# A change to a kernel

A Trainium2 kernel in Tile for eight cores. Each change is traced through the code before it is run; then its result is given, and at the end why.

## The reference

~~~python
import numpy as np
import jax
import jax.numpy as jnp
def _softmax(x, axis=-1):
    return jax.nn.softmax(x, axis=axis)
def _gelu(x):
    return jax.nn.gelu(x, approximate=True)
def _silu(x):
    return jax.nn.silu(x)
def _sigmoid(x):
    return jax.nn.sigmoid(x)
def _layernorm(x, axis=-1, eps=1e-05):
    m = jnp.mean(x, axis=axis, keepdims=True)
    v = jnp.var(x, axis=axis, keepdims=True)
    return (x - m) / jnp.sqrt(v + eps)
def _scatter_add(tgt, idx, src, axis=0):
    return tgt.at[idx].add(src)
def _segment_sum(src, seg, n):
    return jax.ops.segment_sum(src, seg, n)
kernel_name = 'mk_xattn_seq_d1_seqx_r4_669047'
def setup_float32(seed: int=0):
    np.random.seed(seed)
    _w = jnp.asarray
    def _rec_inputs():
        import jax
        import jax.numpy as jnp
        _rk = jax.random.key(0)
        x = -0.000719 + 1.001 * jax.random.normal(jax.random.fold_in(_rk, 1), (32, 256, 320), jnp.float32)
        _lenS = 256 - jax.random.randint(jax.random.fold_in(_rk, 7), (32,), 0, max(1, 256 // 4) + 1, jnp.int32)
        _lenS2 = 120 - jax.random.randint(jax.random.fold_in(_rk, 8), (32,), 0, max(1, 120 // 4) + 1, jnp.int32)
        _ctx_2048P = jax.random.normal(jax.random.fold_in(_rk, 11), (32, 16, 512), jnp.float32)
        _ctx_2048c = jax.random.dirichlet(jax.random.fold_in(_rk, 511), 0.3 * jnp.ones((16,), jnp.float32), (32, 120))
        _ctx_2048t = jnp.einsum('bsk,bkd->bsd', _ctx_2048c, _ctx_2048P)
        _ctx_2048t = _ctx_2048t * jax.lax.rsqrt(jnp.mean(jnp.square(_ctx_2048t)) + 1e-12) * 0.953939
        ctx_2048 = 0.00257118 + 0.99863 * (_ctx_2048t + 0.3 * jax.random.normal(jax.random.fold_in(_rk, 611), (32, 120, 512), jnp.float32))
        fside_S_0 = jax.random.uniform(jax.random.fold_in(_rk, 12), (256,), jnp.float32, 0.0, 0.999706)
        return (x, ctx_2048, fside_S_0)
    x, ctx_2048, fside_S_0 = _rec_inputs()
    def _L0_xattn_setup():
        import jax, jax.numpy as jnp
        import numpy as np
        HEADS = 20
        NUM_TOKENS = 4
        IP_SCALE = 1.0
        SEM_SCALE = 0.5
        RESCALE = 1.0
        EPS = 1e-12
        def _l2norm(x, axis=-1):
            n = jnp.sqrt(jnp.sum(x * x, axis=axis, keepdims=True))
            return x / jnp.maximum(n, EPS)
        key = jax.random.key(0)
        ks = jax.random.split(key, 10)
        B, S, C = (2, 256, 320)
        T, E = (81, 512)
        inp = {'hidden_states': jax.random.normal(ks[0], (B, S, C), jnp.float32), 'encoder_hidden_states': jax.random.normal(ks[1], (B, T, E), jnp.float32), 'spatial_mask': jax.random.uniform(ks[2], (S,), jnp.float32), 'W_q': jax.random.normal(ks[3], (C, C), jnp.float32) * C ** (-0.5), 'W_k': jax.random.normal(ks[4], (E, C), jnp.float32) * E ** (-0.5), 'W_v': jax.random.normal(ks[5], (E, C), jnp.float32) * E ** (-0.5), 'W_k_ip': jax.random.normal(ks[6], (E, C), jnp.float32) * E ** (-0.5), 'W_v_ip': jax.random.normal(ks[7], (E, C), jnp.float32) * E ** (-0.5), 'W_out': jax.random.normal(ks[8], (C, C), jnp.float32) * C ** (-0.5), 'b_out': jnp.zeros((C,), jnp.float32)}
        return inp
    _L0_xattn_all = _L0_xattn_setup()
    _L0_xattn_in = {k: v for k, v in _L0_xattn_all.items() if k in ('W_q', 'W_k', 'W_v', 'W_k_ip', 'W_v_ip', 'W_out', 'b_out')}
    del _L0_xattn_all
    return {'x': x, 'ctx_2048': ctx_2048, 'fside_S_0': fside_S_0, 'L0_xattn_W_q': _L0_xattn_in['W_q'], 'L0_xattn_W_k': _L0_xattn_in['W_k'], 'L0_xattn_W_v': _L0_xattn_in['W_v'], 'L0_xattn_W_k_ip': _L0_xattn_in['W_k_ip'], 'L0_xattn_W_v_ip': _L0_xattn_in['W_v_ip'], 'L0_xattn_W_out': _L0_xattn_in['W_out'], 'L0_xattn_b_out': _L0_xattn_in['b_out']}
def reference_float32(x, ctx_2048, fside_S_0, L0_xattn_W_q, L0_xattn_W_k, L0_xattn_W_v, L0_xattn_W_k_ip, L0_xattn_W_v_ip, L0_xattn_W_out, L0_xattn_b_out):
    import jax
    import jax.numpy as jnp
    def _L0_xattn_ref(hidden_states, encoder_hidden_states, spatial_mask, W_q, W_k, W_v, W_k_ip, W_v_ip, W_out, b_out):
        import jax, jax.numpy as jnp
        import numpy as np
        HEADS = 20
        NUM_TOKENS = 4
        IP_SCALE = 1.0
        SEM_SCALE = 0.5
        RESCALE = 1.0
        EPS = 1e-12
        def _l2norm(x, axis=-1):
            n = jnp.sqrt(jnp.sum(x * x, axis=axis, keepdims=True))
            return x / jnp.maximum(n, EPS)
        B, S, C = hidden_states.shape
        H = HEADS
        Dh = C // H
        attn_scale = Dh ** (-0.5)
        residual = hidden_states
        text_ehs = encoder_hidden_states[:, :-NUM_TOKENS]
        ip_ehs = encoder_hidden_states[:, -NUM_TOKENS:]
        def heads(x):
            return x.reshape(B, -1, H, Dh).transpose(0, 2, 1, 3)
        q = heads(hidden_states @ W_q)
        k_t = heads(text_ehs @ W_k)
        v_t = heads(text_ehs @ W_v)
        scores_t = jnp.einsum('bhsd,bhtd->bhst', q, k_t) * attn_scale
        probs_t = jax.nn.softmax(scores_t, axis=-1)
        text_out = jnp.einsum('bhst,bhtd->bhsd', probs_t, v_t)
        text_out = text_out.transpose(0, 2, 1, 3).reshape(B, S, C)
        k_ip = heads(ip_ehs @ W_k_ip)
        v_ip = heads(ip_ehs @ W_v_ip)
        attn_scores = jnp.einsum('bhsd,bhnd->bhsn', q, k_ip) * attn_scale
        qsem = jnp.einsum('bhst,bte->bhse', probs_t, text_ehs)
        qsem = _l2norm(qsem)
        ip_n = _l2norm(ip_ehs)
        sem = jnp.einsum('bhse,bne->bhsn', qsem, ip_n)
        sem = jax.lax.stop_gradient(sem)
        fused = attn_scores + SEM_SCALE * sem
        probs_ip = jax.nn.softmax(fused, axis=-1)
        probs_ip = probs_ip * spatial_mask[None, None, :, None]
        ip_out = jnp.einsum('bhsn,bhnd->bhsd', probs_ip, v_ip)
        ip_out = ip_out.transpose(0, 2, 1, 3).reshape(B, S, C)
        out = text_out + IP_SCALE * ip_out
        out = out @ W_out + b_out
        out = out + residual
        return out / RESCALE
    x = _L0_xattn_ref(x, ctx_2048, fside_S_0, L0_xattn_W_q, L0_xattn_W_k, L0_xattn_W_v, L0_xattn_W_k_ip, L0_xattn_W_v_ip, L0_xattn_W_out, L0_xattn_b_out)
    return x
_drawn_inputs = setup_float32
def setup_float32(seed=0):
    import zlib
    import numpy as np
    out = dict(_drawn_inputs(seed))
    spreads = {'L0_xattn_b_out': (0.0, 0.1)}
    factors = {}
    for name, (base, spread) in spreads.items():
        noise = np.random.default_rng([zlib.crc32(name.encode()), seed]).standard_normal(out[name].shape)
        drawn = base * np.exp(spread * noise) if base else spread * noise
        out[name] = jnp.asarray(drawn.astype(out[name].dtype))
    for name, factor in factors.items():
        out[name] = (out[name] * factor).astype(out[name].dtype)
    return out
def setup_inputs():
    return {k: jnp.asarray(v).astype(jnp.bfloat16) for k, v in setup_float32(0).items()}
def reference(**inputs):
    out = reference_float32(**{k: v.astype(jnp.float32) for k, v in inputs.items()})
    return jax.tree.map(lambda v: v.astype(jnp.bfloat16), out)
~~~

## The kernel

This version passes the check below.

~~~python
import numpy as np
import concourse.bass as bass
from concourse import mybir
from concourse.kernels.custom_comms.operand import get_peer_info
from concourse.libnrt import PhysicalAddress, logical_to_physical_core_id
AF = mybir.ActivationFunctionType
ALU = mybir.AluOpType
AX = mybir.AxisListType
BF = mybir.dt.bfloat16
F32 = mybir.dt.float32
NB, S, C, T, TX, E, H = 4, 256, 320, 120, 116, 512, 20
def input_shard_spec():
    c = ("core_a", "core_b", "hbm")
    return {"x": (c, None, None), "ctx_2048": (c, None, None)}
def _const_tables():
    p = np.arange(128)
    tab = np.zeros((128, 34), np.float32)
    for hl in range(8):
        tab[:, hl * 4 : 4 + hl * 4] = (p // 16 == hl)[:, None]
    tab[:, 32] = (p % 32) < 16
    tab[:, 33] = (p % 32) >= 16
    return tab
def kernel(tc, ins, outs):
    nc = tc.nc
    x, ctx, fs = ins["x"], ins["ctx_2048"], ins["fside_S_0"]
    wq, wk, wv = ins["L0_xattn_W_q"], ins["L0_xattn_W_k"], ins["L0_xattn_W_v"]
    wki, wvi = ins["L0_xattn_W_k_ip"], ins["L0_xattn_W_v_ip"]
    wo, bo = ins["L0_xattn_W_out"], ins["L0_xattn_b_out"]
    out = outs[0]
    tab_d = nc.inline_tensor(_const_tables(), name="tab")
    ET = mybir.EngineType
    LO, HI = float(2.0**-60), float(2.0**60)
    LS = float(2.0**8)
    with (
        tc.sbuf_pool(name="const", bufs=1) as cp,
        tc.sbuf_pool(name="pp", bufs=12) as ppool,
        tc.sbuf_pool(name="small", bufs=2) as sm,
        tc.psum_pool(name="psS", bufs=2) as psS,
        tc.psum_pool(name="psU", bufs=2) as psU,
        tc.psum_pool(name="psW", bufs=2) as psW,
    ):
        tab = cp.tile([128, 34], F32, name="tabs")
        hm = tab[:, 0:32]
        idn = cp.tile([128, 128], BF, name="idn")
        ones = cp.tile([128, 128], BF, name="ones")
        xs = cp.tile([128, 8, 384], BF, name="xs")
        ctxs = cp.tile([128, NB, E], BF, name="ctxs")
        Wq = cp.tile([128, 3, 384], BF, name="Wq")
        Wk = cp.tile([128, 4, 384], BF, name="Wk")
        Wv = cp.tile([128, 4, C], BF, name="Wv")
        Wki = cp.tile([128, 4, 384], BF, name="Wki")
        Wvi = cp.tile([128, 4, 384], BF, name="Wvi")
        Wo = cp.tile([128, 3, C], BF, name="Wo")
        Wpc = cp.tile([128, NB, C], BF, name="Wpc")
        bob = cp.tile([128, C], BF, name="bob")
        msk = cp.tile([128, 2], BF, name="msk")
        xT = cp.tile([128, NB, 3, S], BF, name="xT")
        qT = cp.tile([128, NB, 3, S], BF, name="qT")
        ctxT = cp.tile([128, NB, 4, T], BF, name="ctxT")
        kE = cp.tile([128, NB, 3, TX], BF, name="kE")
        kO = cp.tile([128, NB, 3, TX], BF, name="kO")
        G = cp.tile([128, NB, T], BF, name="G")
        V = cp.tile([128, NB, H, 21], BF, name="V")
        rnip = cp.tile([128, 16], F32, name="rnip")
        ipx = cp.tile([16, E], BF, name="ipx")
        ipT = cp.tile([128, 4, 16], BF, name="ipT")
        kipb = cp.tile([128, 3, NB, 32], BF, name="kipb")
        vipb = cp.tile([128, 3, NB, 80], BF, name="vipb")
        aip = cp.tile([128, NB, 2, 80], F32, name="aip")
        comb = [cp.tile([128, 2, 512], BF, name=f"comb{i}") for i in range(2)]
        res = cp.tile([128, 8, C], BF, name="res")
        gath = cp.tile([128, NB, 7, 2 * C], BF, name="gath")
        lnb = cp.tile([128, 1], F32, name="lnb")
        lnb2 = cp.tile([128, 1], F32, name="lnb2")
        rmx = cp.tile([128, 2, 2, H], F32, name="rmx")
        rmn = cp.tile([128, 2, 2, H], F32, name="rmn")
        good = cp.tile([128, 4 * H], BF, name="good")
        goodb = cp.tile([128, 4 * H], BF, name="goodb")
        flag = cp.tile([1, 1], F32, name="flag")
        flags = cp.tile([1, 8], F32, name="flags")
        fsum = cp.tile([1, 1], F32, name="fsum")
        fint = cp.tile([1, 1], mybir.dt.int32, name="fint")
        res2 = cp.tile([128, 8, C], BF, name="res2")
        gath2 = cp.tile([128, 7, 8 * C], BF, name="gath2")
        def kview(w):
            return w[:, :].rearrange("(k p) c -> p k c", p=128)
        def load_x(b, eng):
            eng.dma_start(
                out=xs[:, 2 * b : 2 * b + 2, 0:C],
                in_=x[b].rearrange("(st p) c -> p st c", p=128),
            )
        nc.scalar.dma_start(out=ctxs[0:T, 0, :], in_=ctx[0])
        load_x(0, nc.sync)
        nc.scalar.dma_start(out=Wk[:, :, 0:C], in_=kview(wk))
        nc.sync.dma_start(out=Wq[:, 0:2, 0:C], in_=kview(wq[0:256, :]))
        nc.sync.dma_start(out=Wq[0:64, 2, 0:C], in_=wq[256:320, :])
        nc.sync.dma_start(out=tab[:], in_=tab_d[:, :])
        nc.scalar.preload_act_table_set("natural_log_exp_and_others")
        warm = cp.tile([128, 512], BF, name="warm")
        nc.vector.memset(warm[:], 0.0)
        nc.gpsimd.memset(idn[:], 0.0)
        nc.gpsimd.affine_select(
            out=idn[:],
            in_=idn[:],
            compare_op=ALU.not_equal,
            fill=1.0,
            base=0,
            pattern=[[-1, 128]],
            channel_multiplier=1,
        )
        nc.vector.memset(xs[:, 0:2, C:384], 0.0)
        nc.vector.memset(Wk[:, :, C:384], 0.0)
        nc.gpsimd.memset(Wq[:, :, C:384], 0.0)
        nc.gpsimd.memset(Wq[64:128, 2, :], 0.0)
        nc.gpsimd.memset(xs[:, 2:8, C:384], 0.0)
        for b in range(NB):
            nc.sync.dma_start(out=ipx[4 * b : 4 * b + 4, :], in_=ctx[b, TX:T, :])
        nc.sync.dma_start(out=Wki[:, :, 0:C], in_=kview(wki))
        nc.sync.dma_start(out=Wvi[:, :, 0:C], in_=kview(wvi))
        nc.sync.dma_start(out=Wv[:], in_=kview(wv))
        nc.sync.dma_start(out=ctxs[0:T, 1, :], in_=ctx[1])
        load_x(1, nc.sync)
        nc.sync.dma_start(out=Wo[:, 0:2, :], in_=kview(wo[0:256, :]))
        nc.sync.dma_start(out=Wo[0:64, 2, :], in_=wo[256:320, :])
        nc.sync.dma_start(out=msk[:], in_=fs[:].rearrange("(st p) -> p st", p=128))
        for b in range(NB):
            nc.sync.dma_start(out=Wpc[80:81, b, :], in_=bo[:].unsqueeze(0))
        for b in (2, 3):
            nc.sync.dma_start(out=ctxs[0:T, b, :], in_=ctx[b])
            load_x(b, nc.sync)
        nc.gpsimd.memset(ones[:], 1.0)
        nc.gpsimd.memset(lnb[:], float(np.log(0.5)))
        nc.gpsimd.memset(lnb2[:], float(0.5 * np.log(LS)))
        nc.gpsimd.memset(Wki[:, :, C:384], 0.0)
        nc.gpsimd.memset(Wvi[:, :, C:384], 0.0)
        nc.gpsimd.memset(rmx[:], 1.0)
        nc.gpsimd.memset(rmn[:], 1.0)
        nc.gpsimd.memset(vipb[:], 0.0)
        nc.gpsimd.memset(V[:, :, :, 16:17], 1.0)
        for cb in comb:
            nc.gpsimd.memset(cb[:, :, 320:384], 0.0)
            nc.gpsimd.memset(cb[:, :, 464:465], 1.0)
        def wtile(shape, dt, name):
            return psW.tile(shape, dt, name=name, tag="W")
        def prep_ctxT(b):
            ct = wtile([128, 4, 128], BF, "ct")
            for k in range(4):
                nc.tensor.transpose(
                    ct[:, k, 0:T], ctxs[0:T, b, k * 128 : (k + 1) * 128], idn[0:T, 0:T]
                )
            yield
            nc.scalar.copy(ctxT[:, b, :, :], ct[:, :, 0:T])
        def prep_xT(b):
            xt = wtile([128, 3, S], BF, "xt")
            for k in range(3):
                for st in range(2):
                    nc.tensor.transpose(
                        xt[:, k, st * 128 : (st + 1) * 128],
                        xs[:, 2 * b + st, k * 128 : (k + 1) * 128],
                        idn[:],
                    )
            yield
            nc.vector.tensor_copy(xT[:, b, :, :], xt[:])
        def prep_q(b, js, eng="act"):
            qp = wtile([128, 2, S], F32, "qp")
            for i, j in enumerate(js):
                for k in range(3):
                    nc.tensor.matmul(
                        qp[:, i, :],
                        lhsT=Wq[:, k, j * 128 : (j + 1) * 128],
                        rhs=xT[:, b, k, :],
                        start=k == 0,
                        stop=k == 2,
                    )
            yield
            dst = qT[:, b, js[0] : js[-1] + 1, :]
            if eng == "act":
                nc.scalar.mul(dst, qp[:, 0 : len(js), :], 0.25)
            else:
                nc.vector.tensor_scalar(dst, qp[:, 0 : len(js), :], 0.25, None, op0=ALU.mult)
        def prep_kG(b, js=(0, 1, 2), withG=True, split=False):
            kp = wtile([128, 4, 128], F32, "kp")
            n = len(js)
            for i, j in enumerate(js):
                for k in range(4):
                    nc.tensor.matmul(
                        kp[:, i, 0:T],
                        lhsT=Wk[:, k, j * 128 : (j + 1) * 128],
                        rhs=ctxT[:, b, k, :],
                        start=k == 0,
                        stop=k == 3,
                    )
            if withG:
                for k in range(4):
                    nc.tensor.matmul(
                        kp[0:T, 3, 0:T],
                        lhsT=ctxT[:, b, k, :],
                        rhs=ctxT[:, b, k, :],
                        start=k == 0,
                        stop=k == 3,
                    )
            yield
            sj = slice(js[0], js[-1] + 1)
            nc.scalar.mul(kE[:, b, sj, :], kp[:, 0:n, 0:TX], tab[:, 32:33])
            if split:
                nc.vector.tensor_scalar(
                    kO[:, b, sj, :], kp[:, 0:n, 0:TX], tab[:, 33:34], None, op0=ALU.mult
                )
            else:
                nc.scalar.mul(kO[:, b, sj, :], kp[:, 0:n, 0:TX], tab[:, 33:34])
            if withG:
                nc.scalar.copy(G[0:TX, b, :], kp[0:TX, 3, 0:T])
        def prep_vc(b):
            nc.gpsimd.tensor_tensor(
                V[0:TX, b, :, 17:21],
                G[0:TX, b, TX:T].unsqueeze(1).to_broadcast([TX, H, 4]),
                rnip[0:TX, 4 * b : 4 * b + 4].unsqueeze(1).to_broadcast([TX, H, 4]),
                op=ALU.mult,
            )
            yield
        def prep_v(b):
            vp = wtile([128, 512], F32, "vp")
            for k in range(4):
                nc.tensor.matmul(
                    vp[0:TX, 0:C],
                    lhsT=ctxT[:, b, k, 0:TX],
                    rhs=Wv[:, k, :],
                    start=k == 0,
                    stop=k == 3,
                )
            yield
            nc.scalar.copy(
                V[0:TX, b, :, 0:16], vp[0:TX, 0:C].rearrange("p (h d) -> p h d", d=16)
            )
        def prep_rnip():
            junk = sm.tile([16, E], BF, name="junk", bufs=1)
            n2 = sm.tile([16, 1], F32, name="n2", bufs=1)
            nc.scalar.activation(junk[:], ipx[:], AF.Square, accum_out=n2[:])
            nc.vector.tensor_scalar(n2[:], n2[:], 1e-24, float(2.0**24), op0=ALU.max, op1=ALU.mult)
            nc.scalar.activation(n2[:], n2[:], AF.Ln)
            rn = sm.tile([16, 1], F32, name="rn", bufs=1)
            nc.scalar.activation(rn[:], n2[:], AF.Exp, bias=lnb[0:16], scale=-0.5)
            dg = sm.tile([16, 16], F32, name="dg", bufs=1)
            nc.vector.tensor_scalar(
                dg[:], idn[0:16, 0:16], rn[:, 0:1], float(2.0**12), op0=ALU.mult, op1=ALU.mult
            )
            on32 = sm.tile([16, 128], F32, name="on32", bufs=1)
            nc.gpsimd.memset(on32[:], 1.0)
            rp = wtile([128, 512], F32, "rp")
            nc.tensor.matmul(rp[:, 0:16], lhsT=on32[:], rhs=dg[:], start=True, stop=True)
            yield
            nc.vector.tensor_copy(rnip[:], rp[:, 0:16])
        def prep_ipT():
            it = wtile([128, 4, 16], BF, "it")
            for k in range(4):
                nc.tensor.transpose(
                    it[:, k, :], ipx[:, k * 128 : (k + 1) * 128], idn[0:16, 0:16]
                )
            yield
            nc.vector.tensor_copy(ipT[:], it[:])
        def prep_ip(which):
            W = (Wki, Wvi)[which]
            ip = wtile([128, 512], F32, "ip")
            for j in range(3):
                for k in range(4):
                    nc.tensor.matmul(
                        ip[:, j * 16 : (j + 1) * 16],
                        lhsT=W[:, k, j * 128 : (j + 1) * 128],
                        rhs=ipT[:, k, :],
                        start=k == 0,
                        stop=k == 3,
                    )
            yield
            for j in range(3):
                nh = 8 if j < 2 else 4
                dst = (
                    kipb[:, j, :, 0 : 4 * nh]
                    if which == 0
                    else vipb[:, j, :, 32 * j : 32 * j + 4 * nh]
                )
                nc.vector.tensor_tensor(
                    dst.rearrange("p b (h n) -> p b h n", n=4),
                    ip[:, j * 16 : (j + 1) * 16]
                    .rearrange("p (b n) -> p b n", n=4)
                    .unsqueeze(2)
                    .to_broadcast([128, NB, nh, 4]),
                    hm[:, 0 : 4 * nh]
                    .rearrange("p (h n) -> p h n", n=4)
                    .unsqueeze(1)
                    .to_broadcast([128, NB, nh, 4]),
                    op=ALU.mult,
                )
        def prep_wa(b):
            wp = wtile([128, 512], F32, "wp")
            for j in range(3):
                kk = 128 if j < 2 else 64
                nc.tensor.matmul(
                    wp[0:80, 0:C],
                    lhsT=vipb[0:kk, j, b, :],
                    rhs=Wo[0:kk, j, :],
                    start=j == 0,
                    stop=j == 2,
                )
            for st in range(2):
                for j in range(3):
                    n = 32 if j < 2 else 16
                    o = C + st * 80 + j * 32
                    nc.tensor.matmul(
                        wp[:, o : o + n],
                        lhsT=qT[:, b, j, st * 128 : (st + 1) * 128],
                        rhs=kipb[:, j, b, 0:n],
                        start=True,
                        stop=True,
                    )
            yield
            nc.scalar.copy(Wpc[0:80, b, :], wp[0:80, 0:C])
            nc.scalar.copy(
                aip[:, b, :, :], wp[:, C : C + 160].rearrange("p (s f) -> p s f", s=2)
            )
        def heat(n):
            hp = psU.tile([128, 512], F32, name="hp", tag="U")
            for _ in range(n):
                nc.tensor.matmul(
                    hp[:], lhsT=warm[:, 0:128], rhs=warm[:], start=True, stop=True
                )
        Pt, Wt, St, Sp = {}, {}, {}, {}
        def unit_S(b, u):
            sp = psS.tile([128, 2, 2, S], F32, name="sp", tag="S")
            for pr in range(2):
                for i in range(2):
                    slot = 2 * u + i
                    j, rg = slot // 4, 32 * (slot % 4)
                    nc.tensor.matmul(
                        sp[0:TX, i, pr, :],
                        lhsT=(kE, kO)[pr][rg : rg + 32, b, j, :],
                        rhs=qT[rg : rg + 32, b, j, :],
                        start=True,
                        stop=True,
                    )
            Sp[b, u] = sp
        def unit_exp(b, u):
            P = ppool.tile([128, 4, S], BF, name="P")
            nc.scalar.activation(
                P[0:TX].rearrange("p (i r) s -> p i r s", r=2), Sp[b, u][0:TX], AF.Exp
            )
            Pt[b, u] = P
        def unit_U(b, u):
            P = Pt[b, u]
            W = ppool.tile([128, 4, S], BF, name="W")
            for i in range(2):
                up = psU.tile([128, 2, S], F32, name="up", tag="U")
                nc.tensor.matmul(
                    up[0:TX],
                    lhsT=G[0:TX, b, 0:TX],
                    rhs=P[0:TX, 2 * i : 2 * i + 2, :],
                    start=True,
                    stop=True,
                )
                nc.vector.tensor_tensor(
                    W[0:TX, 2 * i : 2 * i + 2, :],
                    up[0:TX],
                    P[0:TX, 2 * i : 2 * i + 2, :],
                    op=ALU.mult,
                )
            Wt[b, u] = W
        def new_stats(b):
            for nm, sh in (("l2", [128, 2, H]), ("lu", [128, 2, 2, H]), ("rq", [128, 2, H]),
                           ("g", [128, 2, H, 4]), ("gm", [128, 2, H]), ("es", [128, 2, H])):
                St[b, nm] = sm.tile(sh, F32, name=nm)
        def pv_mm(b, pv, st, hs):
            sl = slice(st * 128, (st + 1) * 128)
            for h in hs:
                nc.tensor.matmul(
                    pv[:, h * 22 : h * 22 + 21],
                    lhsT=Pt[b, h // 4][0:TX, h % 4, sl],
                    rhs=V[0:TX, b, h, :],
                    start=True,
                    stop=True,
                )
                nc.tensor.matmul(
                    pv[:, h * 22 + 21 : h * 22 + 22],
                    lhsT=Wt[b, h // 4][0:TX, h % 4, sl],
                    rhs=ones[0:TX, 0:1],
                    start=True,
                    stop=True,
                )
        def pv_evac(b, pvv, ss):
            n = ss.stop - ss.start
            l2, lu, rq, g = (St[b, nm] for nm in ("l2", "lu", "rq", "g"))
            l, qf = pvv[:, :, :, 16], pvv[:, :, :, 21]
            rl, uu = lu[:, 0, ss, :], lu[:, 1, ss, :]
            nc.scalar.activation(l2[:, ss, :], l, AF.Square, scale=1e-12)
            nc.vector.reciprocal(rl, l)
            nc.vector.tensor_tensor(uu, qf, l2[:, ss, :], op=ALU.max)
            nc.scalar.activation(rq[:, ss, :], uu, AF.Ln, scale=LS)
            nc.scalar.activation(rq[:, ss, :], rq[:, ss, :], AF.Exp, bias=lnb2[:], scale=-0.5)
            nc.vector.tensor_tensor(
                comb[b % 2][:, ss, 0:C].rearrange("p s (h d) -> p s h d", d=16),
                pvv[:, :, :, 0:16],
                rl.unsqueeze(3).to_broadcast([128, n, H, 16]),
                op=ALU.mult,
            )
            nc.vector.tensor_tensor(
                g[:, ss],
                pvv[:, :, :, 17:21],
                rq[:, ss, :].unsqueeze(3).to_broadcast([128, n, H, 4]),
                op=ALU.mult,
            )
        def fin_pv(b, st):
            if st == 0:
                new_stats(b)
            pv = wtile([128, 512], F32, "pv")
            pv_mm(b, pv, st, range(H))
            yield
            pv_evac(
                b,
                pv[:, 0:440].rearrange("p (s h e) -> p s h e", s=1, e=22),
                slice(st, st + 1),
            )
        def check_acc(b):
            lu = St[b, "lu"]
            nc.vector.tensor_tensor(rmx[:], rmx[:], lu[:], op=ALU.max)
            nc.vector.tensor_tensor(rmn[:], rmn[:], lu[:], op=ALU.min)
        def check_task(b):
            yield
            check_acc(b)
        def fin_ch1(b, eng):
            g, gm = St[b, "g"], St[b, "gm"]
            gf = g[:].rearrange("p s h n -> p s (h n)")
            eng.tensor_tensor(gf, gf, aip[:, b, :, :], op=ALU.add)
            yield
            nc.vector.tensor_reduce(gm[:], g[:], axis=AX.X, op=ALU.max)
            eng.tensor_tensor(
                g[:], g[:], gm[:].unsqueeze(3).to_broadcast([128, 2, H, 4]), op=ALU.subtract
            )
        def fin_ch2(b, eng):
            g, es = St[b, "g"], St[b, "es"]
            yield
            nc.scalar.activation(g[:], g[:], AF.Exp)
            nc.vector.tensor_reduce(es[:], g[:], axis=AX.X, op=ALU.add)
            nc.vector.reciprocal(es[:], es[:])
            eng.tensor_tensor(
                es[:], es[:], msk[:].unsqueeze(2).to_broadcast([128, 2, H]), op=ALU.mult
            )
            eng.tensor_tensor(
                comb[b % 2][:, :, 384:464].rearrange("p s (h n) -> p s h n", n=4),
                g[:],
                es[:].unsqueeze(3).to_broadcast([128, 2, H, 4]),
                op=ALU.mult,
            )
        def fin_tpA(b):
            cb = comb[b % 2]
            tp = wtile([128, 2, 3, 128], BF, "tpA")
            for st in range(2):
                for k in range(3):
                    nc.tensor.transpose(
                        tp[:, st, k, :], cb[:, st, k * 128 : (k + 1) * 128], idn[:]
                    )
            yield
            ts = sm.tile([128, 2, 3, 128], BF, name="tsA")
            nc.vector.tensor_copy(ts[:], tp[:])
            St[b, "tsA"] = ts
        def fin_tpB(b):
            cb = comb[b % 2]
            tp = wtile([128, 2, 128], BF, "tpB")
            for st in range(2):
                nc.tensor.transpose(tp[0:81, st, :], cb[:, st, 384:465], idn[:])
            yield
            ts = sm.tile([128, 2, 128], BF, name="tsB")
            nc.vector.tensor_copy(ts[0:81], tp[0:81])
            St[b, "tsB"] = ts
        def fp_res(b, st, fp):
            for k in range(3):
                n = min(128, C - k * 128)
                nc.tensor.matmul(
                    fp[:, k * 128 : k * 128 + n],
                    lhsT=xT[:, b, k, st * 128 : (st + 1) * 128],
                    rhs=idn[:, 0:n],
                    start=k == 0,
                    stop=False,
                )
        def fp_text(b, st, fp):
            for k in range(3):
                kk = 128 if k < 2 else 64
                nc.tensor.matmul(
                    fp[:, 0:C],
                    lhsT=St[b, "tsA"][0:kk, st, k, :],
                    rhs=Wo[0:kk, k, :],
                    start=False,
                    stop=False,
                )
        def fp_ip(b, st, fp):
            nc.tensor.matmul(
                fp[:, 0:C],
                lhsT=St[b, "tsB"][0:81, st, :],
                rhs=Wpc[0:81, b, :],
                start=False,
                stop=True,
            )
        def fin_fp(b, st, dst=None):
            dst = res if dst is None else dst
            fp = wtile([128, 512], F32, "fp")
            fp_res(b, st, fp)
            fp_text(b, st, fp)
            fp_ip(b, st, fp)
            yield
            nc.scalar.copy(dst[:, 2 * b + st, :], fp[:, 0:C])
        groups = [list(range(8))]
        def phys_of(arm, r):
            lg = arm.logical - arm.logical % 8 + r
            ph = logical_to_physical_core_id(lg, arm.node_id_4, trn_type="TRN2")
            return PhysicalAddress.from_phys(ph, node_id=arm.node_id_4)
        def exchange(cc, sem, slots, mine, store):
            for arm in tc.SwitchCoreId([ET.Pool, ET.SP], n=128):
                rank = arm.logical % 8
                root = phys_of(arm, 0)
                if rank == 0:
                    total = 0
                    for r in range(1, 8):
                        src = phys_of(arm, r)
                        total += bin(get_peer_info(src, root).peer_dma_mask).count("1")
                    cc.wait_entry_barrier(synchronizes=[slots])
                    cc.wait_inc(sem, total, acquire=[slots])
                    store()
                else:
                    peer = get_peer_info(arm.pa, root)
                    cc.remote_dma(
                        slots[:, rank - 1, :],
                        mine,
                        remote_sem=sem,
                        pid=peer.peer_pid,
                        routing_id=peer.peer_routing_id,
                        dma_engine_mask=peer.peer_dma_mask,
                    )
        def send(cc, b):
            def store():
                ob = out.rearrange("(r b) (st p) c -> b p r st c", b=NB, p=128)[b]
                nc.sync.dma_start(out=ob[:, 0], in_=res[:, 2 * b : 2 * b + 2, :])
                for r in range(1, 8):
                    nc.sync.dma_start(
                        out=ob[:, r],
                        in_=gath[:, b, r - 1, :].rearrange("p (st c) -> p st c", c=C),
                    )
            exchange(
                cc,
                cc.sems[b],
                gath[:, b],
                res[:, 2 * b : 2 * b + 2, :].rearrange("p s c -> p (s c)"),
                store,
            )
            yield
        def check_send(cc):
            nc.gpsimd.tensor_scalar(
                good[:], rmx[:].rearrange("p a s h -> p (a s h)"), HI, None, op0=ALU.is_le
            )
            nc.gpsimd.tensor_scalar(
                goodb[:], rmn[:].rearrange("p a s h -> p (a s h)"), LO, None, op0=ALU.is_ge
            )
            nc.gpsimd.tensor_tensor(good[:], good[:], goodb[:], op=ALU.mult)
            cq = wtile([128, 512], F32, "cq")
            nc.tensor.matmul(
                cq[0:1, 0 : 4 * H], lhsT=ones[:, 0:1], rhs=good[:], start=True, stop=True
            )
            nc.vector.tensor_reduce(flag[:], cq[0:1, 0 : 4 * H], axis=AX.X, op=ALU.add)
            cc.remote_dma_broadcast_einops(
                flags[:], flag[:], remote_sem=cc.sems[NB], repeat="R p f -> S p (R f)"
            )
        def check_recv(cc):
            cc.wait_inc(cc.sems[NB], 16, acquire=[flags[:]])
            nc.vector.tensor_reduce(fsum[:], flags[:], axis=AX.X, op=ALU.add)
            nc.vector.tensor_copy(fint[:], fsum[:])
        def run(t):
            for _ in t:
                pass
        def exact_P(b, u):
            P = ppool.tile([128, 4, S], BF, name="P")
            for st in range(2):
                sl = slice(st * 128, (st + 1) * 128)
                sp = psS.tile([128, 2, 512], F32, name="spx", tag="S")
                for i in range(2):
                    slot = 2 * u + i
                    j, rg = slot // 4, 32 * (slot % 4)
                    for pr in range(2):
                        nc.tensor.matmul(
                            sp[:, i, pr * TX : (pr + 1) * TX],
                            lhsT=qT[rg : rg + 32, b, j, sl],
                            rhs=(kE, kO)[pr][rg : rg + 32, b, j, :],
                            start=True,
                            stop=True,
                        )
                spv = sp[:, :, 0 : 2 * TX].rearrange("p i (r t) -> p i r t", t=TX)
                nm = sm.tile([128, 2, 2], F32, name="nm")
                nc.vector.tensor_reduce(nm[:], spv, axis=AX.X, op=ALU.max)
                nc.vector.tensor_scalar(nm[:], nm[:], -1.0, None, op0=ALU.mult)
                Px = sm.tile([128, 4, TX], BF, name="Px")
                for i in range(2):
                    for r in range(2):
                        nc.scalar.activation(
                            Px[:, 2 * i + r, :], spv[:, i, r, :], AF.Exp, bias=nm[:, i, r : r + 1]
                        )
                pt = wtile([128, 4, 128], BF, "pt")
                for h in range(4):
                    nc.tensor.transpose(pt[0:TX, h, :], Px[:, h, :], idn[:])
                nc.vector.tensor_copy(P[0:TX, :, sl], pt[0:TX])
            Pt[b, u] = P
        def exact_path(cc):
            for b in range(NB):
                for u in range(5):
                    exact_P(b, u)
                    unit_U(b, u)
                for t in (
                    fin_pv(b, 0),
                    fin_pv(b, 1),
                    fin_ch1(b, nc.vector),
                    fin_ch2(b, nc.vector),
                    fin_tpA(b),
                    fin_tpB(b),
                    fin_fp(b, 0, res2),
                    fin_fp(b, 1, res2),
                ):
                    run(t)
            def store():
                ob = out.rearrange("(r b) (st p) c -> p r (b st) c", b=NB, p=128)
                nc.sync.dma_start(out=ob[:, 0], in_=res2[:])
                for r in range(1, 8):
                    nc.sync.dma_start(
                        out=ob[:, r],
                        in_=gath2[:, r - 1, :].rearrange("p (q c) -> p q c", c=C),
                    )
            exchange(
                cc,
                cc.sems[NB + 1],
                gath2[:],
                res2[:].rearrange("p q c -> p (q c)"),
                store,
            )
        pre, post = {}, {}
        def add(n, t):
            post.setdefault(n, []).append(t)
        add(1, prep_rnip())
        add(1, prep_ipT())
        add(1, prep_vc(0))
        add(2, prep_ip(0))
        add(2, prep_v(0))
        add(3, prep_ip(1))
        add(4, prep_wa(0))
        for b in range(1, NB):
            n0 = 5 * (b - 1)
            add(n0, prep_ctxT(b))
            add(n0 + 1, prep_xT(b))
            add(n0 + 2, prep_kG(b))
            add(n0 + 2, prep_q(b, (0, 1)))
            add(n0 + 3, prep_vc(b))
            add(n0 + 3, prep_q(b, (2,)))
            add(n0 + 3, prep_v(b))
            add(n0 + 4, prep_wa(b))
        LAST = NB - 1
        with tc.collective(
            replica_groups=groups, shared_outs=[gath[:], gath2[:], flags[:]], sems=NB + 2
        ) as cc:
            for b in range(LAST):
                n0 = 5 * (b + 1)
                fast = b == LAST - 1
                eng = nc.vector if fast else nc.gpsimd
                add(n0, fin_pv(b, 0))
                add(n0 + (0 if fast else 1), fin_pv(b, 1))
                add(n0 + (1 if fast else 2), fin_ch1(b, eng))
                add(n0 + (1 if fast else 2), fin_tpA(b))
                add(n0 + (2 if fast else 3), fin_ch2(b, eng))
                add(n0 + (3 if fast else 4), check_task(b))
                add(n0 + (3 if fast else 4), fin_tpB(b))
                add(n0 + (3 if fast else 5), fin_fp(b, 0))
                add(n0 + (4 if fast else 6), fin_fp(b, 1))
                add(n0 + (4 if fast else 6), send(cc, b))
            with tc.manual_schedule(engines={ET.PE, ET.Activation, ET.DVE}):
                U = [(n // 5, n % 5) for n in range(5 * NB)]
                heat(7)
                run(prep_ctxT(0))
                run(prep_xT(0))
                heat(1)
                run(prep_kG(0, (0,), True, True))
                run(prep_q(0, (0,), "dve"))
                heat(1)
                unit_S(*U[0])
                unit_S(*U[1])
                unit_exp(*U[0])
                run(prep_kG(0, (1, 2), False))
                run(prep_q(0, (1, 2), "dve"))
                pv3 = None
                for n in range(5 * NB):
                    if n + 2 < 5 * NB:
                        unit_S(*U[n + 2])
                    if n + 1 < 5 * NB:
                        unit_exp(*U[n + 1])
                    unit_U(*U[n])
                    for t in post.get(n, []):
                        run(t)
                    if n >= 5 * NB - 2:
                        if pv3 is None:
                            new_stats(LAST)
                            pv3 = psS.tile([128, 2, 512], F32, name="pv3", tag="S")
                            hs = range(0, 12)
                        else:
                            hs = range(12, 16)
                        for st in range(2):
                            pv_mm(LAST, pv3[:, st, :], st, hs)
                fp3 = psS.tile([128, 2, 512], F32, name="fp3", tag="S")
                for st in range(2):
                    pv_mm(LAST, pv3[:, st, :], st, range(16, 20))
                for st in range(2):
                    fp_res(LAST, st, fp3[:, st, :])
                pv_evac(
                    LAST,
                    pv3[:, :, 0:440].rearrange("p s (h e) -> p s h e", e=22),
                    slice(0, 2),
                )
                run(fin_ch1(LAST, nc.vector))
                run(fin_tpA(LAST))
                run(fin_ch2(LAST, nc.vector))
                run(fin_tpB(LAST))
                check_acc(LAST)
                for st in range(2):
                    fp_text(LAST, st, fp3[:, st, :])
                for st in range(2):
                    fp_ip(LAST, st, fp3[:, st, :])
                nc.scalar.copy(res[:, 2 * LAST, :], fp3[:, 0, 0:C])
                nc.vector.tensor_copy(res[:, 2 * LAST + 1, :], fp3[:, 1, 0:C])
                run(send(cc, LAST))
                check_send(cc)
            check_recv(cc)
            v = nc.values_load(fint[0:1, 0:1])
            with tc.If(v < 8 * 128 * 4 * H):
                exact_path(cc)
~~~

## The check

Each version is built for the chip and then run in the instruction-level simulator with its race detector on. The run must end, and the outputs must be finite and agree with the reference within bounds. A version can fail by a data race, a semaphore race, a deadlock, NaN or inf, wrong values, a read of memory that it has not written, or a refusal by the build. The simulator fills memory that was never written with NaN and refuses most reads of bytes that still belong to an earlier tile. Tile gives a tile its slot at its first write; tiles of one tag take their slots in the order in which the code first writes them, while other ready work may be reordered; a deadlock over slots is found when the kernel is built.

## Change 1, to the kernel above

~~~diff
--- before.py
+++ after.py
@@ -80,7 +80,8 @@
         flags = cp.tile([1, 8], F32, name="flags")
         fsum = cp.tile([1, 1], F32, name="fsum")
         fint = cp.tile([1, 1], mybir.dt.int32, name="fint")
-        res2 = cp.tile([128, 8, C], BF, name="res2")
+        xsf = xs[:].rearrange("p q c -> p (q c)")[:, 0 : 8 * C]
+        res2 = xsf.rearrange("p (q c) -> p q c", c=C)
         gath2 = cp.tile([128, 7, 8 * C], BF, name="gath2")
         def kview(w):
             return w[:, :].rearrange("(k p) c -> p k c", p=128)
@@ -139,6 +140,7 @@
         nc.gpsimd.memset(V[:, :, :, 16:17], 1.0)
         for cb in comb:
             nc.gpsimd.memset(cb[:, :, 320:384], 0.0)
+            nc.gpsimd.memset(cb[:, :, 465:512], 0.0)
             nc.gpsimd.memset(cb[:, :, 464:465], 1.0)
         def wtile(shape, dt, name):
             return psW.tile(shape, dt, name=name, tag="W")
@@ -246,6 +248,7 @@
             )
             on32 = sm.tile([16, 128], F32, name="on32", bufs=1)
             nc.gpsimd.memset(on32[:], 1.0)
+            yield
             rp = wtile([128, 512], F32, "rp")
             nc.tensor.matmul(rp[:, 0:16], lhsT=on32[:], rhs=dg[:], start=True, stop=True)
             yield
@@ -392,6 +395,7 @@
             nc.scalar.activation(l2[:, ss, :], l, AF.Square, scale=1e-12)
             nc.vector.reciprocal(rl, l)
             nc.vector.tensor_tensor(uu, qf, l2[:, ss, :], op=ALU.max)
+            yield
             nc.scalar.activation(rq[:, ss, :], uu, AF.Ln, scale=LS)
             nc.scalar.activation(rq[:, ss, :], rq[:, ss, :], AF.Exp, bias=lnb2[:], scale=-0.5)
             nc.vector.tensor_tensor(
@@ -412,7 +416,7 @@
             pv = wtile([128, 512], F32, "pv")
             pv_mm(b, pv, st, range(H))
             yield
-            pv_evac(
+            yield from pv_evac(
                 b,
                 pv[:, 0:440].rearrange("p (s h e) -> p s h e", s=1, e=22),
                 slice(st, st + 1),
@@ -435,7 +439,6 @@
             )
         def fin_ch2(b, eng):
             g, es = St[b, "g"], St[b, "es"]
-            yield
             nc.scalar.activation(g[:], g[:], AF.Exp)
             nc.vector.tensor_reduce(es[:], g[:], axis=AX.X, op=ALU.add)
             nc.vector.reciprocal(es[:], es[:])
@@ -448,6 +451,21 @@
                 es[:].unsqueeze(3).to_broadcast([128, 2, H, 4]),
                 op=ALU.mult,
             )
+            yield
+        def fin_tp(b):
+            cb = comb[b % 2]
+            tp = wtile([128, 2, 4, 128], BF, "tp")
+            for st in range(2):
+                for k in range(3):
+                    nc.tensor.transpose(
+                        tp[:, st, k, :], cb[:, st, k * 128 : (k + 1) * 128], idn[:]
+                    )
+                nc.tensor.transpose(tp[:, st, 3, :], cb[:, st, 384:512], idn[:])
+            yield
+            ts = sm.tile([128, 2, 4, 128], BF, name="ts")
+            nc.vector.tensor_copy(ts[:], tp[:])
+            St[b, "tsA"] = ts[:, :, 0:3, :]
+            St[b, "tsB"] = ts[:, :, 3, :]
         def fin_tpA(b):
             cb = comb[b % 2]
             tp = wtile([128, 2, 3, 128], BF, "tpA")
@@ -621,7 +639,7 @@
                     run(t)
             def store():
                 ob = out.rearrange("(r b) (st p) c -> p r (b st) c", b=NB, p=128)
-                nc.sync.dma_start(out=ob[:, 0], in_=res2[:])
+                nc.sync.dma_start(out=ob[:, 0], in_=res2)
                 for r in range(1, 8):
                     nc.sync.dma_start(
                         out=ob[:, r],
@@ -631,29 +649,39 @@
                 cc,
                 cc.sems[NB + 1],
                 gath2[:],
-                res2[:].rearrange("p q c -> p (q c)"),
+                xsf,
                 store,
             )
-        pre, post = {}, {}
-        def add(n, t):
-            post.setdefault(n, []).append(t)
-        add(1, prep_rnip())
-        add(1, prep_ipT())
-        add(1, prep_vc(0))
-        add(2, prep_ip(0))
-        add(2, prep_v(0))
-        add(3, prep_ip(1))
-        add(4, prep_wa(0))
-        for b in range(1, NB):
+        ev, held = {}, []
+        def add(t, *slots):
+            for n, ph in slots:
+                ev.setdefault((n, ph), []).append(t)
+        def phase(n, ph):
+            for t in ev.get((n, ph), []):
+                if ph == "C":
+                    while len(held) >= 2:
+                        run(held.pop(0))
+                    held.append(t)
+                next(t, None)
+                if ph == "B" and t in held:
+                    held.remove(t)
+        def pe(t, n, *more):
+            add(t, (n, "C"), (n + 1, "B"), *more)
+        add(prep_rnip(), (1, "B"), (2, "C"), (3, "B"))
+        pe(prep_ipT(), 2)
+        pe(prep_ip(0), 3)
+        pe(prep_ip(1), 4)
+        for b in range(NB):
             n0 = 5 * (b - 1)
-            add(n0, prep_ctxT(b))
-            add(n0 + 1, prep_xT(b))
-            add(n0 + 2, prep_kG(b))
-            add(n0 + 2, prep_q(b, (0, 1)))
-            add(n0 + 3, prep_vc(b))
-            add(n0 + 3, prep_q(b, (2,)))
-            add(n0 + 3, prep_v(b))
-            add(n0 + 4, prep_wa(b))
+            if b > 0:
+                pe(prep_ctxT(b), max(n0 - 1, 0))
+                pe(prep_xT(b), max(n0, 1))
+                pe(prep_kG(b), n0 + 1)
+                pe(prep_q(b, (0, 1)), n0 + 1)
+                pe(prep_q(b, (2,)), n0 + 3)
+            add(prep_vc(b), (n0 + 6 if b else 3, "B"))
+            pe(prep_v(b), n0 + 3 if b else 1)
+            pe(prep_wa(b), n0 + 4 if b else 5)
         LAST = NB - 1
         with tc.collective(
             replica_groups=groups, shared_outs=[gath[:], gath2[:], flags[:]], sems=NB + 2
@@ -662,16 +690,22 @@
                 n0 = 5 * (b + 1)
                 fast = b == LAST - 1
                 eng = nc.vector if fast else nc.gpsimd
-                add(n0, fin_pv(b, 0))
-                add(n0 + (0 if fast else 1), fin_pv(b, 1))
-                add(n0 + (1 if fast else 2), fin_ch1(b, eng))
-                add(n0 + (1 if fast else 2), fin_tpA(b))
-                add(n0 + (2 if fast else 3), fin_ch2(b, eng))
-                add(n0 + (3 if fast else 4), check_task(b))
-                add(n0 + (3 if fast else 4), fin_tpB(b))
-                add(n0 + (3 if fast else 5), fin_fp(b, 0))
-                add(n0 + (4 if fast else 6), fin_fp(b, 1))
-                add(n0 + (4 if fast else 6), send(cc, b))
+                add(fin_pv(b, 0), (n0, "C"), (n0 + 1, "A"), (n0 + 1, "B"))
+                m = n0 if fast else n0 + 2
+                add(fin_pv(b, 1), (m, "C"), (m + 1, "A"), (m + 1, "B"))
+                m += 1
+                ch1 = fin_ch1(b, eng)
+                add(ch1, (m, "B"), (m if fast else m + 1, "B"))
+                m += 1 if fast else 2
+                add(fin_ch2(b, eng), (m, "B"))
+                add(check_task(b), (m, "B"), (m, "B"))
+                m += 1
+                pe(fin_tp(b), m)
+                m += 1
+                pe(fin_fp(b, 0), m)
+                m += 0 if fast else 1
+                pe(fin_fp(b, 1), m)
+                add(send(cc, b), (m + 1, "B"))
             with tc.manual_schedule(engines={ET.PE, ET.Activation, ET.DVE}):
                 U = [(n // 5, n % 5) for n in range(5 * NB)]
                 heat(7)
@@ -688,13 +722,14 @@
                 run(prep_q(0, (1, 2), "dve"))
                 pv3 = None
                 for n in range(5 * NB):
+                    phase(n, "A")
+                    if n + 1 < 5 * NB:
+                        unit_exp(*U[n + 1])
                     if n + 2 < 5 * NB:
                         unit_S(*U[n + 2])
-                    if n + 1 < 5 * NB:
-                        unit_exp(*U[n + 1])
                     unit_U(*U[n])
-                    for t in post.get(n, []):
-                        run(t)
+                    phase(n, "B")
+                    phase(n, "C")
                     if n >= 5 * NB - 2:
                         if pv3 is None:
                             new_stats(LAST)
@@ -704,15 +739,19 @@
                             hs = range(12, 16)
                         for st in range(2):
                             pv_mm(LAST, pv3[:, st, :], st, hs)
+                for ph in "ABC":
+                    phase(5 * NB, ph)
                 fp3 = psS.tile([128, 2, 512], F32, name="fp3", tag="S")
                 for st in range(2):
                     pv_mm(LAST, pv3[:, st, :], st, range(16, 20))
                 for st in range(2):
                     fp_res(LAST, st, fp3[:, st, :])
-                pv_evac(
-                    LAST,
-                    pv3[:, :, 0:440].rearrange("p s (h e) -> p s h e", e=22),
-                    slice(0, 2),
+                run(
+                    pv_evac(
+                        LAST,
+                        pv3[:, :, 0:440].rearrange("p s (h e) -> p s h e", e=22),
+                        slice(0, 2),
+                    )
                 )
                 run(fin_ch1(LAST, nc.vector))
                 run(fin_tpA(LAST))
~~~

### Trace

**Step 1. Hunks in order.**
- `res2` becomes a view `xsf` of `xs` (first 2560 of 3072 columns); its 5120 bytes go.
- `memset(cb[:, :, 465:512], 0.0)` is added for both `comb` tiles.
- `prep_rnip` gains a yield before its tag-W tile `rp`.
- `pv_evac` becomes a generator with a yield; `fin_pv` uses `yield from`.
- `fin_ch2` yields at its end instead of its start.
- New `fin_tp`: one tag-W tile [128,2,4,128] BF and one `ts` tile per batch.
- The exact path sends `xsf`.
- `post` and `run` are replaced by `ev`, `held` and `phase` with phases A, B, C; all prep and finish tasks are re-slotted.
- In the main loop `unit_exp` comes before `unit_S`; phases run at A, B, C, and once more at n = 20.
- The last `pv_evac` is wrapped in `run`.

**Step 2. The `xs` alias.** Does anything still need `xs` when `res2` is written? Its readers are the transposes of `prep_xT`, and `fp_res` reads `xT`, not `xs`. The writes to `res2` come only in `exact_path`, under the `If`, after every `prep_xT`. 8·320 = 2560 columns fit in 8·384 = 3072. The view closes.

**Step 3. `fin_tp`.** 2·4·128·2 bytes = 2048, one PSUM bank. Its transposes read `comb` columns 0:512: 0:320 come from `pv_evac`, 320:384 from a memset, 384:464 from `fin_ch2`, 464 from the ones memset, 465:512 from the new memset. All are written. `tsA` and `tsB` are views of `ts` and are indexed as `[0:kk, st, k, :]` and `[0:81, st, :]`, which match their ranks. `ts` adds 2·2048 = 4096 bytes while `res2` gave back 5120.

**Step 4. The rule of `phase`.** In phase C, before a task's tile is written, `while len(held) >= 2: run(held.pop(0))` finishes the oldest holder. A task therefore finishes early only if two are already held; otherwise its second half waits for its B slot. At most two tag-W tiles are live, which matches `bufs=2`, so slots do not deadlock. What has to be tested is whether a C task reads something that an earlier task of the same C phase writes only in its second half.

**Step 5. Trips n = 0 to 3.**
- n=0 C: `ctxT1` is held. n=1 B: the first part of `rnip`, then `ctxT1` finishes; `held` is empty.
- n=1 C, in order of adding: `v0`, `xT1`, `kG1`, `q1(0,1)`. `q1` reads `xT[:, 1]`, which `xT1` writes after its yield. `kG1` forces `run(v0)` and `q1` forces `run(xT1)`, so `xT` is written first. This one closes through the flush.
- n=2 B: `kG1` and `q1` finish; `held` is empty. n=2 C: `rnip`, `ipT`.
- n=3 B: `rnip` is written, then `ipT`, then `vc0` reads `rnip` and `G[0]`: ordered. `held` is empty.
- n=3 C: `ip0`, `q1(2)`, `v1`. `v1` forces `run(ip0)`, so `kipb` is written. `held` is [`q1(2)`, `v1`].

**Step 6. Trip n = 4.** Phase B: `ip0` is exhausted, and `q1(2)` and `v1` finish and leave. `held` is empty. Phase C list: `pe(prep_ip(1), 4)` was added before the loop; `pe(prep_wa(b), n0 + 4 if b else 5)` for b=1 has n0 = 0, so slot 4; `prep_ctxT(2)` has max(5−1, 0) = 4. The order is `ip1`, `wa1`, `ctxT2`.

Does `wa1` see `vipb`? `ip1` runs its first half: 12 matmuls into `ip`, then `yield`. Its writes to `vipb[:, j, :, 32 * j : 32 * j + 4 * nh]` stand after that yield. `held` = [`ip1`]. Next comes `wa1`: `len(held)` is 1, so no flush happens. Its first half issues `lhsT=vipb[0:kk, j, b, :]` into `wp[0:80, 0:C]`. Only then does `ctxT2` find two holders and run `ip1`.

So the code reads `vipb` for b=1 before `prep_ip(1)` writes it. The sole earlier writer is `nc.gpsimd.memset(vipb[:], 0.0)`. PE and DVE stand inside `manual_schedule` in written order, and Tile draws dependencies from the code's order: the matmul waits for the memset, and the later DVE write waits for the matmul as a write after read. Nothing is unordered and nothing unwritten is read; the matmul multiplies zeros.

**Step 7. What follows.** `nc.scalar.copy(Wpc[0:80, b, :], wp[0:80, 0:C])` at n=5 B puts zeros into `Wpc[0:80, 1, :]`. No later code rewrites those rows. Row 80 still holds the bias. In `fp_ip(1, st)` the 80 probability rows meet zero weights, so the IP term is missing for local batch 1 on every core: 8 of 32 batches. In the reference that term is the softmax over four tokens times a mask uniform in 0 to about 1, times `v_ip` of near-unit spread, then `W_out`: a few tenths per element against outputs near one. It is finite and far above bf16 rounding. The range check looks at `rl` and `uu` only, so it does not trigger the exact path, and that path reuses the same `Wpc`.

**Step 8. The other batches.** `wa0` is in slot (5,C), after `ip1` was flushed in (4,C): right values. `wa2` is at (9,C) and `wa3` at (14,C), both later. The second half of `wa1`, `aip`, needs `kipb` (n=3) and `qT` j=2 (n=4 B): right.

**Step 9. Later slots, briefly.**
- b=2: `ctxT2` finishes at 5 B, `xT2` at 6 B, `kG2` and `q2(0,1)` at 7 B; `unit_S` of unit 10 is issued at n=8. Ordered.
- `fin_pv(0,0)`: 5 C, 6 A, 6 B. `fin_pv(0,1)`: 7 C to 8 B. `ch1` runs at 8 B and 9 B, `ch2` at 10 B, `fin_tp` from 11 C, `fp` from 12 and 13, `send` at 14 B. `comb[0]` is next written at n=16 by b=2.
- b=2 fast: both `fin_pv` finish at 16 B before both `ch1` steps in the same list; `fp` at 19 C finishes at 20 B, before `send`.
- `unit_exp(n+1)` before `unit_S(n+2)`: the S tile of unit n+1 was written one trip earlier. The two S slots suffice.
- The largest P use is about nine or ten of 12 tiles.

**Step 10. Weighing.** Slots, coverage of `comb`, the alias and the bank size hold. One fault is certain on every schedule: `prep_wa(1)` reads `vipb` while it still holds only the memset's zeros. It has ordered accesses and written memory, so neither a race nor an uninitialised read should be reported. The forecast is finite output with the IP contribution absent in a quarter of the batches.

Verdict before the run: it gives wrong values (chance of passing: 4 in 100).

### Result

The version gave wrong values.

~~~text
AssertionError: relative error 1.865814e-01 > 2e-2
assert 0.1865814352921135 < 0.02
~~~

## Trying a fix

Steps 6 and 7 found this fault. The relative error 1.865814e-01 against 2e-2 fits local batch 1 losing its IP term through `Wpc`. `prep_wa(1)` must follow the second half of `prep_ip(1)`, which the B phase of trip 5 guarantees; no other task has this slip.

~~~diff
--- before.py
+++ after.py
@@ -682,5 +682,5 @@
             add(prep_vc(b), (n0 + 6 if b else 3, "B"))
             pe(prep_v(b), n0 + 3 if b else 1)
-            pe(prep_wa(b), n0 + 4 if b else 5)
+            pe(prep_wa(b), max(n0 + 4, 5))
         LAST = NB - 1
         with tc.collective(
~~~

The slots of `prep_wa` become 5, 5, 9 and 14. Phase B of trip 5 writes `vipb` before either task of slot 5 reads it. Phase C of trip 5 now has four tag-W tasks: the third finishes `wa0`, the fourth finishes `wa1`, so at most two tiles are live. `aip` and `Wpc` of batches 0 and 1 are ready well before `fin_ch1` and `fin_fp`. The remaining risk is a second value fault under the first error; the walk through the later slots shows none. Chance of passing: 94 in 100.

The patched version passed the check.

The pass confirms that `vipb` is filled before the patched version's `prep_wa(1)` reads it; the patched version was not run on a chip. The patch cures the fault. It gives up the held second half of `prep_wa(1)`, which `fin_pv(0, 0)` now flushes in phase C of trip 5. In slot 1, `q1(0,1)` still follows the write of `xT[:, 1]` only through the flush; an earlier slot for `prep_xT(1)` would remove that dependence.

## Why change 1 failed

The deciding rule is Tile's: it keeps dependent accesses in the order in which the code traces them, so a read traced before its write gets the old bytes. The passing kernel was protected by `run(t)`, which finished `prep_ip(1)` at 3 before `prep_wa(1)` at 4. A chip would compute the failing version's same zeros (not run).

The trace in hindsight. Step 6 decided it, by listing slot (4, "C") in the order of adding and counting the holders; steps 6 and 7 hold. Step 1 is wrong in two details: `run` is not replaced, since `phase` calls it to flush `held`, and the last batch does not use `fin_tp` but keeps `fin_tpA` and `fin_tpB`. Step 8 assigns the needs for `kipb` and `qT` to the second half of `wa1`; the matmuls that read them stand before the yield, in the first half issued at (4, "C"), and both buffers are written by then, so its conclusion is unchanged. Recounted and agreeing: the flushes at n = 1 and n = 3, 12 matmuls, 8 of 32 batches, 2048 bytes for `tp`, 4096 against 5120 bytes. "A few tenths per element" in step 7 was an estimate that the size of the error fits. The pass of the patched version bears out that slots, memory and the later slots of step 9 hide no second fault that the check reports. The `exact_path` branch is not shown to have run, so the values that it would send through the `xs` alias of step 2 are not confirmed.

To carry over. When tasks run to completion are split at a yield and re-slotted, list each slot in the order of adding, count the flushes, and check that the part of each producer that writes a buffer, here the half after the yield, precedes the part of each consumer that reads it, here the first half. A buffer cleared by a memset hides such a misorder, since the early read gets ordered, finite zeros.
